# A change to a kernel

A Trainium2 kernel in raw Bass. Each change is traced through the code before it is run; then its result is given, and at the end why.

## The inputs

From the reference program:

~~~python
kernel_name = 'mk_decoder_preln_d1_seqx_r8_9339b6'
~~~

The reference program's inputs, by name, type and shape:

~~~text
x: float32 [16, 256, 128]
ctx_768: float32 [16, 1601, 96]
L0_attn_w_q: float32 [128, 128]
L0_attn_b_q: float32 [128]
L0_attn_w_k: float32 [128, 128]
L0_attn_b_k: float32 [128]
L0_attn_w_v: float32 [128, 128]
L0_attn_b_v: float32 [128]
L0_attn_w_out: float32 [128, 128]
L0_attn_b_out: float32 [128]
L0_xattn_Wq: float32 [128, 1024]
L0_xattn_Wk: float32 [96, 1024]
L0_xattn_Wv: float32 [96, 1024]
L0_xattn_Wo: float32 [1024, 128]
L0_xattn_bo: float32 [128]
L0_ffn_attention_mask: float32 [4, 1, 512, 512]
L0_ffn_position_ids: int32 [4, 512]
L0_ffn_router_w: float32 [128, 1]
L0_ffn_router_b: float32 [1]
L0_ffn_wq: float32 [128, 128]
L0_ffn_wk: float32 [128, 128]
L0_ffn_wv: float32 [128, 128]
L0_ffn_wo: float32 [128, 128]
L0_ffn_w1: float32 [128, 512]
L0_ffn_w2: float32 [512, 128]
L0_ffn_ln1: float32 [128]
L0_ffn_ln2: float32 [128]
~~~

## The kernel

This version passes the check below. Parts that the changes do not touch are left out, as marked.

~~~python
from collections import namedtuple
from contextlib import ExitStack
import numpy as np
import concourse.bass as bass
from concourse import mybir
F32 = mybir.dt.float32
BF16 = mybir.dt.bfloat16
F16 = mybir.dt.float16
I32 = mybir.dt.int32
ALU = mybir.AluOpType
ACT = mybir.ActivationFunctionType
AX_X = mybir.AxisListType.X
AX_XY = mybir.AxisListType.XY
P = 128
B, S, D = 16, 256, 128
T = S // P
NC, DC = 1601, 96
H, DH = 16, 64
KT = 13
KP = -(-NC // KT)
KFULL = NC - (KP - 1) * KT
EVEN_ROWS = KP // 16 * 16
HP = H // 2
QD = 4
MC = H * DC // P
QC = MC // QD
W2 = 2 * S
TILES = HP * KT
TOTAL = B * TILES
LAST_PAIRS = TOTAL // 2 - 4
F = 512
FH, FD = 16, 8
CAP = S // 8
NSEL = CAP - 1
MB, MS = 4, 512
NG = B // 4
LN_EPS, RMS_EPS = 1e-5, 1e-6
ROPE_BASE = 10000.0
PRING = 10
ERING = 12
AV_LAG = 8
ROUND_LAG = 2
LO_LAG = 4
NQ = 4
NKEY = KT * KP // NQ
EARLY = 4
SA_SCALE = float(D) ** -0.5
TURN = (6.28125, 0.00193500518798828125, 3.0199159819560e-07)
MAGIC = 1.5 * 2.0 ** 23
REST = 2.0 ** -6
KEEP = 1.0 - REST
SHIFT = 6
EXPONENT = 0x7F800000
SHIFT_ROW = 4096.0
LEAST = -3.0e38
PI = 3.1415925
Step = namedtuple("Step", "kind a i")
def self_attention(b):
    return [(k, b) for k in ("ln_stats0", "ln0", "sa_t", "sa_qk", "sa_v", "sa_s", "sa_turn", "sa_o",
                             "ln_stats1", "sa_n2", "sa_f")]
def chosen(gq):
    kinds = ((1, "c_gather"), (0, "c_rs1"), (0, "c_ra1"), (1, "c_turn"), (1, "c_qkm"), (0, "c_rope"), (1, "c_val"),
             (1, "c_tqk"), (0, "c_keys"), (1, "c_sc"), (1, "c_texp"), (0, "c_den"), (1, "c_att"), (1, "c_tatt"),
             (1, "c_po"), (0, "c_rs2"), (0, "c_ra2"), (1, "c_thid"), (1, "c_up"), (1, "c_down"))
    return [(u, (k, gq)) for u, k in kinds] + [(1, ("c_scat", gq, b4)) for b4 in range(4)]
SA_PLACES = (4, 6, 8, 10, 30, 32, 56)
SEL_PLACE = 34
TURN_PLACES = (58, 60, 62, 64)
SIGMA_PLACE = 71
CHOSEN_PLACES = (82, 84, 86, 88, 90, 97)
Q_LEAD, MAX_LEAD, ROW_LEAD = 38, 35, 9
FIRST_HEADS = ((2, 4, 0, 6, 8), (4, 8, 7, 19, 20), (8, 12, 20, 40, 43), (12, 16, 43, 66, 69))
def beside_plan():
    at = {}
    for gq in range(NG - 1):
        places = iter([TILES * b + k for b in range(4 * gq + 4, 4 * gq + 8) for k in CHOSEN_PLACES])
        n = 0
        for uses_bank, step in chosen(gq):
            n = next(p for p in places if p > n) if uses_bank else n + 1
            at.setdefault(n // TILES, []).append((n % TILES, step))
    return at
def transposes_of(b):
    return [("ctx_t", b, part, t0, min(t0 + 7, KT)) for part in range(2) for t0 in (0, 7)]
def context_of(b):
    return [(k, b, x) for k in ("ctx_hi", "ctx_lo") for x in range(2)]
def spread(steps, first, last):
    return [(first + k * (last - first + 1) // len(steps), step) for k, step in enumerate(steps)]
def maximum(n, ht):
    return [("diff", n, ht), ("base", n, ht), ("fold", n, ht)]
def ahead(n):
    if n == 0:
        todo = [(max(KT * hp - Q_LEAD, 5 * hp - 5), ("q", n, hp)) for hp in range(2, HP)]
        groups = FIRST_HEADS
    else:
        todo = [(KT * hp - Q_LEAD, ("q", n, hp)) for hp in range(HP)]
# ... lines 96 to 102 left out
def plan(b, beside):
    n = b + 1
    todo = [(k, step) for k, step in ahead(b) if k >= 0]
    if b >= 1:
        after = AV_LAG + KT + 5
# ... lines 108 to 110 left out
    if b == 0:
        todo += [(k, ("gm", q, part)) for k, (q, part) in enumerate(((0, 2), (0, 3), (1, 2), (1, 3)))]
# ... lines 113 to 131 left out
    turns = transposes_of(0)
# ... lines 133 to 139 left out
    groups, todo = beside_plan(), []
# ... lines 141 to 159 left out
        done = n - AV_LAG - (KT - 1)
        if done >= 2 and (done - 2) % KT == 0:
            out.append(("norm", (done - 2) // KT))
        for late, step in ((1, ("turn_u", 0)), (3, ("turn_u", 1)), (5, ("proj",))):
# ... lines 164 to 176 left out
SPARE = {
    "sa_t": "sa_xT", "sa_qk": "sa_k", "sa_v": "sa_vp", "sa_s": "sa_ex", "sa_turn": "sa_exT", "sa_o": "sa_x1",
    "sa_f": "x2_lo", "wvo": "crow", "ctx_t": "ct", "q": "q_lo", "placemax": "pm_hi", "turn_u": "ut", "proj": "pj_x",
# ... lines 180 to 185 left out
    def __init__(self, eng):
        self.eng, self.seen = eng, {}
    def wait_ge(self, sem, value):
        if self.seen.get(id(sem), 0) < value:
            self.eng.wait_ge(sem, value)
            self.seen[id(sem)] = value
def build(nc, a, out):
    with ExitStack() as ctx:
        def sb(name, shape, dt=F32, until=ctx):
            return until.enter_context(nc.sbuf_tensor(name, shape, dt))
        sems = {}
        def sg(name):
            if name not in sems:
                sems[name] = ctx.enter_context(nc.semaphore(name))
            return sems[name]
        pe, act, dve, pool, sp = nc.tensor, nc.scalar, nc.vector, nc.gpsimd, nc.sync
        PS = ctx.enter_context(nc.psum_tensor("PS", [P, 8, 512], F32))
        ident = sb("ident", [P, P])
# ... lines 204 to 213 left out
        wvo = sb("wvo", [P, P])
        cols = sb("cols", [P, 3])
        xbo = sb("xbo", [P, P])
        crow = sb("crow", [P, P])
# ... lines 218 to 226 left out
        posi = sb("posi", [P, MB, T], I32)
        msk = sb("msk", [P, MB, T, S])
        X = sb("X", [P, B * T, D])
        XW = D + 1 + FD
        X3 = sb("X3", [P, 4, T, XW])
        GT = sb("GT", [P, 4, T, CAP])
        stats = sb("stats", [P, 3, T, 6])
        mv = sb("mv", [P, 3, T, 2])
        rstd = sb("rstd", [P, 3, T])
        junk = sb("junk", [P, 8, S], BF16)
        cnt = sb("cnt", [P, 2, 3, T])
        wraw = sb("wraw", [P, 2, T])
        keep = sb("keep", [P, 2, T])
        rank = sb("rank", [P, 2, T])
        posf = sb("posf", [P, MB * T])
        ang = sb("ang", [P, MB * T, FD // 2])
        turns = sb("turns", [P, MB * T, FD // 2])
        trig = sb("trig", [P, MB, T, 2, FD // 2])
        XS = sb("XS", [P, XW])
# ... lines 246 to 248 left out
        ss = sb("ss", [P, 2])
# ... lines 250 to 252 left out
        QK = sb("QK", [P, 2, FH, 2, FD // 2])
        QR = sb("QR", [P, 2, FH, 2, FD // 2])
        rt = sb("rt", [P, 2, 2 * FH, FD // 2])
        fqkT = sb("fqkT", [P, 2, P])
        VX = sb("VX", [P, 4, FH // 4, 32])
        KX = sb("KX", [P, 4, FH, CAP])
        SC = sb("SC", [P, FH, CAP])
        fmx = sb("fmx", [P, FH])
        fden = sb("fden", [P, FH])
        ON = sb("ON", [P, FH, FD])
        oT = sb("oT", [P, P])
        XA = sb("XA", [P, D])
        hn2T = sb("hn2T", [P, P])
        GTt = sb("GTt", [P, T, 4 * CAP])
        spread_keys = KX[:, :, :, :].rearrange("p b h k -> p b (h k)")
        HT = spread_keys[:, 0, :].rearrange("p (f n) -> p f n", n=P)
        eT = spread_keys[:, 1, :].rearrange("p (h q) -> p h q", q=P)
        hn4 = spread_keys[:, 2, :].rearrange("p (b r k) -> p b r k", b=4, r=4)
        GS = spread_keys[:, 3, 0:T * P].rearrange("p (t q) -> p t q", q=P)
        X2T = sb("X2T", [P, 2, 2, S], BF16)
        G = sb("G", [P, 2, H, DC], BF16)
        M = sb("M", [P, MC, D])
        rden_u = sb("rden_u", [P, 2, 4])
# ... lines 276 to 280 left out
        AH = sb("AH", [DC + 1, H * S], F16)
        AL = sb("AL", [DC, H * S], F16)
        KD = [sb(f"KD{i}", [DC, 2 * NKEY], F16) for i in range(2)]
# ... lines 284 to 286 left out
        sigma = sb("sigma", [P, 4])
        u_scale = sb("u_scale", [P, 4])
        U = [sb(f"U{i}", [P, 4, DC + 1]) for i in range(2)]
        Un = [sb(f"Un{i}", [P, T, 4, DC]) for i in range(2)]
        UT = sb("UT", [P, T, QC, P])
# ... lines 292 to 299 left out
        den = sb("den", [P, T])
        rden = sb("rden", [P, T])
# ... lines 302 to 312 left out
        PF = sb("PF", [KP, PRING, W2])
        EH = sb("EH", [KP, ERING, W2], F16)
        EL = sb("EL", [KP, ERING, W2], F16)
# ... lines 316 to 320 left out
        GM_BANKS = ((2, 3, 6, 6), (4, 5, 6, 6))
        HEAD_BANKS = (7, 6, 0, 1)
        TAIL_BANKS = (0, 1, 2, 3, 4, 6, 7)
        LAST_TURN = ("turn_u", B - 1, QD - 1, 1)
        LAST_SUMS = B * HP - 1
        G2 = G[:, :, :, :].rearrange("p w (j e) c -> p w e j c", e=2)
        M_CHUNKS = [of for m in range(HP // 2)
                    for of in (((2 * m, 0),), ((2 * m, P), (2 * m + 1, -64)), ((2 * m + 1, 64),))]
        CONST_IDENT, CONST_TURNS, CONST_ALL = 5, 12, 28
        HALVES = (slice(0, 7), slice(7, KT))
        BUSY = {("sa_t", 0): 8, ("sa_qk", 0): 1, ("sa_turn", 0): 3, ("sa_o", 0): 2,
# ... lines 332 to 344 left out
        M_PLACED = {}
# ... lines 346 to 349 left out
        def rounded(p):
            if p >= LAST_PAIRS:
                return sg("eh_act"), p - LAST_PAIRS + LAST_PAIRS // 4 + 1
            return (sg("eh_act"), p // 4 + 1) if p % 4 == 0 else (sg("eh_dve"), p // 4 * 3 + p % 4)
        def lowered(p):
            return (sg("lo_dve"), p - LAST_PAIRS + 1) if p >= LAST_PAIRS else (sg("lo_pool"), p + 1)
        def bank_of(s):
            k = spare_place[(s.kind, *s.a)]
            if k < head_upto:
                return HEAD_BANKS[k % 4]
            if (s.kind, *s.a) == LAST_TURN:
                return 2
            return 7 if k < tail_from else TAIL_BANKS[(k - tail_from) % 7]
        def left(s):
            return sg(SPARE[s.kind]), s.i * (T if s.kind == "sel_row" else 1)
        def last_of_head(bank):
            return left([s for k, s in enumerate(spare[:head_upto]) if HEAD_BANKS[k % 4] == bank][-1])
        def freed(s):
            k = spare_place[(s.kind, *s.a)]
            if k == head_upto:
                return last_of_head(7)
            if (s.kind, *s.a) == LAST_TURN:
                return sg("relu"), len(fold_of)
            before = k - 4 if k < head_upto else k - 1 if k < tail_from else k - 7
            if before < 0 or tail_from <= k < tail_from + 6:
                return None
            if k == tail_from + 6:
                before = tail_from - 1
            return left(spare[before])
        def base_bank(b, ht):
            return 4 if b == 0 and ht < 2 * T and ht % 2 else 0
        fold_of = {s.a: s.i for s in order if s.kind == "fold"}
        def tensor_program():
            w = Waits(pe)
            def bank_free(s):
                k = spare_place[(s.kind, *s.a)]
                if tail_from <= k < tail_from + 6:
                    w.wait_ge(sg("un_last"), 1)
                    w.wait_ge(sg("relu"), len(fold_of))
                    w.wait_ge(sg("fold"), len(fold_of))
                    w.wait_ge(sg("ex"), TOTAL)
                elif freed(s):
                    w.wait_ge(*freed(s))
                return bank_of(s)
            w.wait_ge(sg("const"), CONST_IDENT)
            wide = identb[:, :].rearrange("p (o c) -> p o c", o=1).to_broadcast([P, 4, P])
            def keep_busy(*step):
                bank = 6 if step == ("placemax", 0, 0, 2) else 5
                for _ in range(BUSY.get(step, 0)):
                    pe.matmul(PS[:, bank, :], identb[:, :], wide, start=True, stop=True)
            for s in order:
# ... lines 401 to 473 left out
                elif k == "proj":
                    b, qd = s.a
                    last = (b, qd) == (B - 1, QD - 1)
                    w.wait_ge(sg("ut"), T * i - 1)
                    kb = bank_of(s) if last else bank_free(s)
                    w.wait_ge(sg("m_done"), 2 * (qd // 2 + 1))
                    for t in range(T):
                        if t == T - 1:
                            w.wait_ge(sg("ut_last" if last else "ut"), 1 if last else T * i)
                        for c in range(QC):
                            m = pe.matmul(PS[:, kb, t * D:(t + 1) * D], UT[:, t, c, :], M[:, qd * QC + c, :],
                                          start=(c == 0), stop=(c == QC - 1))
# ... lines 486 to 512 left out
                elif k == "sigma":
                    w.wait_ge(sg("cmx"), i)
                    kb = bank_free(s)
                    pe.transpose(PS[:, kb, 0:KP], cmx[:, :].to_broadcast([KP, P]),
                                 ident[0:KP, 0:KP]).then_inc(sg("sg_mm"), 1)
                elif k == "sa_t":
                    w.wait_ge(sg("xn"), i)
# ... lines 520 to 711 left out
        def scalar_program():
# ... lines 713 to 720 left out
            for s in order:
# ... lines 722 to 755 left out
                elif k == "turn_u" and (k, *s.a) != LAST_TURN:
                    b, qd, t = s.a
                    w.wait_ge(sg("ut_mm"), i)
                    w.wait_ge(sg("pj_mm"), b * QD + qd)
                    act.activation(UT[:, t, :, :], PS[:, bank_of(s), 0:QC * P].rearrange("p (c q) -> p c q", q=P),
                                   ACT.Copy, scale=u_scale[:, b % 4:b % 4 + 1]).then_inc(sg("ut"), 1)
# ... lines 762 to 829 left out
                elif k == "gm" and s.a[1] < 2:
# ... lines 831 to 833 left out
                    act.activation(G2[:, 0, even, 4 * q:4 * q + 4, :], g, ACT.Copy,
                                   scale=DH ** -0.5).then_inc(sg("g_hi"), 1)
                elif k == "trig":
                    w.wait_ge(sg("trig_step"), 12)
# ... lines 838 to 875 left out
        def vector_program():
            w = Waits(dve)
            dve.memset(wvd[:, :, :], 0.0).then_inc(sg("wvd_zero"), 1)
            def normalize(which, b, dst_of, done):
                w.wait_ge(sg(f"ln_rstd{which}"), b + 1)
                for t in range(T):
                    m = dve.tensor_scalar(dst_of(t), X[:, T * b + t, :], mv[:, which, t, 0:1],
                                          rstd[:, which, t:t + 1], ALU.subtract, ALU.mult)
                m.then_inc(sg(done), 1)
            for s in order:
                k, i = s.kind, s.i
# ... lines 887 to 925 left out
                elif k == "norm" and s.a[0] == LAST_SUMS:
# ... lines 927 to 930 left out
                    dve.reciprocal(rden_u[:, x % 2, :], sums[:, :, DC]).then_inc(sg("ur_last"), 1)
                    w.wait_ge(sg("ur_last"), 1)
                    w.wait_ge(sg("ut_mm"), T * (B * QD - 2))
                    dve.tensor_tensor(
                        Un[1][:, :, 2:4, :].rearrange("p t h c -> p h t c"),
# ... lines 936 to 938 left out
                elif k == "norm":
                    x, = s.a
                    w.wait_ge(sg("u"), x + 1)
                    if x >= 2:
                        w.wait_ge(sg("un"), x - 1)
                    dve.reciprocal(rden_u[:, x % 2, :], U[x % 2][:, :, DC]).then_inc(sg("u_r"), 1)
                elif (k, *s.a) == LAST_TURN:
                    b, qd, t = s.a
                    w.wait_ge(sg("ut_mm"), i)
                    w.wait_ge(sg("pj_mm"), b * QD + qd)
                    dve.tensor_scalar(UT[:, t, :, :], PS[:, bank_of(s), 0:QC * P].rearrange("p (c q) -> p c q", q=P),
                                      u_scale[:, b % 4:b % 4 + 1], None, ALU.mult).then_inc(sg("ut_last"), 1)
                elif k == "proj":
                    b, qd = s.a
                    w.wait_ge(sg("pj_mm"), i)
                    w.wait_ge(sg("bo_added"), b + 1)
                    w.wait_ge(sg("pj_x"), i - 1)
                    dve.tensor_tensor(X[:, T * b:T * b + T, :], PS[:, bank_of(s), 0:T * D].rearrange("p (t d) -> p t d", d=D),
                                      X[:, T * b:T * b + T, :], ALU.add).then_inc(sg("pj_x"), 1)
                elif k == "ctx_scale" and s.a[0] == 0:
                    w.wait_ge(sg("sigma"), 1)
                    dve.tensor_scalar(Cf[:, :, :], Cf[:, :, :], sigma[0:KP, 0:1], None,
                                      ALU.mult).then_inc(sg("c_scaled"), 1)
# ... lines 962 to 966 left out
                elif k == "sigma":
# ... lines 968 to 970 left out
                    w.wait_ge(sg("sg_mm"), i)
                    dve.tensor_reduce(e, PS[:, bank_of(s), 0:KP], AX_X, ALU.max).then_inc(sg("sg_max"), 1)
                    w.wait_ge(sg("sg_max"), i)
                    dve.tensor_scalar(e, e, 2.0 ** -60, None, ALU.max).then_inc(sg("sg_step"), 1)
                    w.wait_ge(sg("sg_step"), 3 * i - 2)
                    dve.tensor_scalar(e.bitcast(I32), e.bitcast(I32), EXPONENT, None, ALU.bitwise_and).then_inc(sg("sg_step"), 1)
                    w.wait_ge(sg("sg_step"), 3 * i - 1)
                    dve.tensor_scalar(inverse.bitcast(I32), e.bitcast(I32), -1.0, float((254 + SHIFT + 6) << 23), ALU.mult,
                                      ALU.add).then_inc(sg("sg_step"), 1)
                    w.wait_ge(sg("sg_step"), 3 * i)
                    dve.tensor_scalar(u_scale[:, j:j + 1], top[:, j:j + 1], 2.0 ** -SHIFT, None,
                                      ALU.mult).then_inc(sg("sigma"), 1)
                elif k == "ctx_lo":
                    b, x = s.a
# ... lines 985 to 991 left out
                elif k in ("ln_stats0", "ln_stats1", "ln_stats2"):
# ... lines 993 to 1004 left out
                    m.then_inc(sg(f"ln_stats{which}"), 1)
                    w.wait_ge(sg(f"ln_stats{which}"), i)
                    for t in range(T):
                        m = dve.bn_aggr(mv[:, which, t, :], stats[:, which, t, :])
                    m.then_inc(sg(f"ln_mv{which}"), 1)
                elif k == "ln0":
                    b, = s.a
# ... lines 1012 to 1023 left out
                elif k == "sa_o":
                    b, = s.a
                    w.wait_ge(sg("sa_ex"), i)
                    dve.reciprocal(rden[:, :], den[:, :]).then_inc(sg("sa_rden"), 1)
                    w.wait_ge(sg("sa_o_mm"), i)
                    w.wait_ge(sg("sa_xc"), i)
                    w.wait_ge(sg("sa_rden"), i)
# ... lines 1031 to 1050 left out
                    dve.tensor_tensor(crow[:, :], PS[:, bank_of(s), P:2 * P], brow[:, :], ALU.add).then_inc(sg("crow"), 1)
                elif k == "gm":
# ... lines 1053 to 1061 left out
                    else:
                        w.wait_ge(sg("m_mm"), 2 * q + even + 1)
                        c0 = (2 * q + even) * QC
                        dve.tensor_copy(M[:, c0:c0 + QC, :], PS[:, bank, 0:QC * P].rearrange(
                            "p (c d) -> p c d", d=P)).then_inc(sg("m_done"), 1)
                elif k == "trig":
                    n, f = MB * T, FD // 2
                    step = 0
                    w.wait_ge(sg("in_pos"), 16)
                    w.wait_ge(sg("const"), CONST_TURNS)
                    dve.tensor_copy(posf[:, :], posi[:, :, :].rearrange("p b t -> p (b t)")).then_inc(sg("trig_step"), 1)
                    w.wait_ge(sg("trig_step"), 1)
                    dve.tensor_tensor(ang[:, :, :], posf[:, :].rearrange("p (n o) -> p n o", o=1).to_broadcast([P, n, f]),
                                      inv_freq[:, :].rearrange("p (o f) -> p o f", o=1).to_broadcast([P, n, f]),
                                      ALU.mult).then_inc(sg("trig_step"), 1)
                    w.wait_ge(sg("trig_step"), 2)
                    dve.tensor_scalar(turns[:, :, :], ang[:, :, :], float(1 / (2 * np.pi)), MAGIC, ALU.mult,
                                      ALU.add).then_inc(sg("trig_step"), 1)
                    w.wait_ge(sg("trig_step"), 3)
                    dve.tensor_scalar(turns[:, :, :], turns[:, :, :], -MAGIC, None, ALU.add).then_inc(sg("trig_step"), 1)
                    for j, part in enumerate(TURN):
                        w.wait_ge(sg("trig_step"), 4 + j)
                        dve.scalar_tensor_tensor(out=ang[:, :, :], in0=turns[:, :, :], scalar=-part, in1=ang[:, :, :],
                                                 op0=ALU.mult, op1=ALU.add).then_inc(sg("trig_step"), 1)
                    tr = trig[:, :, :, :, :].rearrange("p b t w f -> p (b t) w f")
                    w.wait_ge(sg("trig_step"), 7)
                    dve.tensor_scalar(tr[:, :, 0, :], ang[:, :, :], float(np.pi / 2), None,
                                      ALU.add).then_inc(sg("trig_step"), 1)
                    w.wait_ge(sg("trig_step"), 8)
                    dve.tensor_scalar(turns[:, :, :], tr[:, :, 0, :], PI, -2 * np.pi, ALU.is_gt,
                                      ALU.mult).then_inc(sg("trig_step"), 1)
                    w.wait_ge(sg("trig_step"), 9)
                    dve.tensor_tensor(tr[:, :, 0, :], tr[:, :, 0, :], turns[:, :, :], ALU.add).then_inc(sg("trig_step"), 1)
                    w.wait_ge(sg("trig_step"), 10)
                    dve.tensor_scalar(tr[:, :, 0, :], tr[:, :, 0, :], -PI, PI, ALU.max, ALU.min).then_inc(sg("trig_step"), 1)
                    dve.tensor_scalar(tr[:, :, 1, :], ang[:, :, :], -PI, PI, ALU.max, ALU.min).then_inc(sg("trig_step"), 1)
                elif k == "sel_w":
# ... lines 1099 to 1110 left out
                    m.then_inc(sg("wraw"), 1)
                    w.wait_ge(sg("wraw"), i)
# ... lines 1113 to 1129 left out
                elif k == "sel_rank":
# ... lines 1131 to 1134 left out
                    dve.tensor_scalar(keep[:, j, :], cnt[:, j, 1, :], NSEL + 0.5, None,
                                      ALU.is_gt).then_inc(sg("sel_keep"), 1)
                    w.wait_ge(sg("sel_keep"), i)
# ... lines 1138 to 1172 left out
                elif k == "c_rope":
# ... lines 1174 to 1182 left out
                    dve.tensor_tensor(rt[:, 1, :, :], src[:, :, 0, :], si, ALU.mult).then_inc(sg("c_rt"), 1)
                    w.wait_ge(sg("c_rt"), i)
                    dve.tensor_tensor(dst[:, :, 0, :], dst[:, :, 0, :], rt[:, 0, :, :], ALU.subtract)
                    dve.tensor_tensor(dst[:, :, 1, :], dst[:, :, 1, :], rt[:, 1, :, :], ALU.add).then_inc(sg("c_rope"), 1)
                elif k == "c_val":
                    w.wait_ge(sg("cv_mm"), i)
# ... lines 1189 to 1200 left out
                elif k == "c_sc":
                    w.wait_ge(sg("csc_mm"), i)
                    w.wait_ge(sg("const"), CONST_ALL)
                    dve.scalar_tensor_tensor(
# ... lines 1205 to 1208 left out
                        op0=ALU.mult, op1=ALU.add).then_inc(sg("c_sc0"), 1)
                    w.wait_ge(sg("c_sc0"), i)
                    dve.tensor_reduce(fmx[:, :], SC[:, :, 0:NSEL], AX_X, ALU.max).then_inc(sg("c_fmx"), 1)
                    w.wait_ge(sg("c_fmx"), i)
                    dve.tensor_tensor(SC[:, :, 0:NSEL], SC[:, :, 0:NSEL],
                                      fmx[:, :].rearrange("p (h o) -> p h o", o=1).to_broadcast([P, FH, NSEL]),
                                      ALU.subtract).then_inc(sg("c_scs"), 1)
                elif k == "c_den":
                    w.wait_ge(sg("c_exp"), i)
                    dve.tensor_reduce(fden[:, :], SC[:, :, 0:NSEL], AX_X, ALU.add).then_inc(sg("c_d0"), 1)
                    w.wait_ge(sg("c_d0"), i)
                    dve.reciprocal(fden[:, :], fden[:, :]).then_inc(sg("c_den"), 1)
                elif k == "c_att":
                    w.wait_ge(sg("cat_mm"), i)
# ... lines 1223 to 1245 left out
        def pool_program():
            w = Waits(pool)
            made = 0
            def const(*made_now):
                nonlocal made
                for ins in made_now:
                    made += 1
                    ins.then_inc(sg("const"), 1)
            def const_ready():
                w.wait_ge(sg("const"), made)
            def rsqrt(dst, var, n, scale, eps, eps_done, done, i):
                pool.tensor_scalar(dst, var, scale, eps, ALU.mult, ALU.add).then_inc(sg(eps_done), 1)
                w.wait_ge(sg(eps_done), i)
                pool.tensor_tensor(dst, dst, minus_half[:, 0:n], ALU.pow).then_inc(sg(done), 1)
            for t in (ident, identb):
                const(pool.memset(t[:, :], 0.0))
# ... lines 1262 to 1268 left out
            for s in order:
# ... lines 1270 to 1302 left out
                elif k in ("ln_stats0", "ln_stats1", "ln_stats2"):
                    which = int(k[-1])
                    w.wait_ge(sg(f"ln_mv{which}"), i)
                    rsqrt(rstd[:, which, :], mv[:, which, :, 1], T, 1.0, LN_EPS, f"ln_eps{which}", f"ln_rstd{which}", i)
                elif k == "lo" and s.a[0] < LAST_PAIRS:
# ... lines 1308 to 1347 left out
                elif k in ("c_rs1", "c_rs2"):
                    n = int(k[-1])
                    w.wait_ge(sg(f"c_ss{n}"), i)
                    rsqrt(ss[:, n - 1:n], ss[:, n - 1:n], 1, 1.0 / D, RMS_EPS, f"c_eps{n}", f"c_rms{n}", i)
# ... lines 1352 to 1357 left out
            def row(name):
                return a[name].rearrange("(o n) -> o n", o=1).to_broadcast([P, a[name].shape[0]])
            def load_x(b):
                sp.dma_start(X4[:, b, :, :], x_dram[:, b, :, :]).then_inc(sg(f"in_x{min(b, 2)}"), 16)
            def load_context(b):
                c, upto = a["ctx_768"], (KP - 1) * KT
                if b >= 1:
                    w.wait_ge(sg("c_split"), 2 * b)
                whole = c[b, 0:upto, :].rearrange("(p t) d -> p t d", t=KT)
                for ps in (slice(0, EVEN_ROWS), slice(EVEN_ROWS, KP - 1)):
                    sp.dma_start(Cf[ps, :, :], whole[ps, :, :]).then_inc(sg("in_ctx"), 16)
                sp.dma_start(Cf[KP - 1:KP, 0:KFULL, :],
                             c[b, upto:NC, :].rearrange("(o t) d -> o t d", o=1)).then_inc(sg("in_ctx"), 16)
                sp.dma_start(Cf[KP - 1:KP, KFULL:KT, :],
                             c[b, NC - (KT - KFULL):NC, :].rearrange("(o t) d -> o t d", o=1)).then_inc(sg("in_ctx"), 16)
# ... lines 1373 to 1429 left out
_NAMES = {
# ... lines 1431 to 1437 left out
_TRANSPOSED = {
# ... lines 1439 to 1441 left out
def kernel(**inputs):
# ... lines 1443 to 1446 left out
    for names, flip in ((_NAMES, False), (_TRANSPOSED, True)):
        for name, source in names.items():
# ... lines 1449 to 1451 left out
            aps[name] = nc.dram_tensor(f"in_{name}", v.shape, mybir.dt.from_np(v.dtype), kind="ExternalInput").ap()
    out = nc.dram_tensor("out_x", (B, S, D), F32, kind="ExternalOutput").ap()
# ... lines 1454 to 1457 left out
~~~

## The check

Each version is built for the chip and then run in the instruction-level simulator with its race detector on. The run must end, and the outputs must be finite and agree with the reference within bounds. A version can fail by a data race, a semaphore race, a deadlock, NaN or inf, wrong values, a read of memory that it has not written, or a refusal by the build. The simulator fills memory that was never written with NaN and refuses most reads of bytes that still belong to an earlier tile.

## Change 1, to the kernel above

~~~diff
--- before.py
+++ after.py
@@ -109,6 +109,7 @@
                  (SEL_PLACE + 1, ("sel_count", b - 1, 0)), (SEL_PLACE + 3, ("sel_count", b - 1, 1)),
                  (SEL_PLACE + 10, ("sel_rank", b - 1))]
     if b == 0:
+        todo += [(5, ("mtop",))] + [(10 + 4 * qd, ("msplit", qd)) for qd in range(QD)]
         todo += [(k, ("gm", q, part)) for k, (q, part) in enumerate(((0, 2), (0, 3), (1, 2), (1, 3)))]
         todo += [(9, ("ln_stats0", 1)), (12, ("ln0", 1))]
         todo += [(10 + 4 * x, ("load_x", x)) for x in range(2, B)] + [(72, ("load_rest",))]
@@ -176,7 +177,7 @@
     return steps
 SPARE = {
     "sa_t": "sa_xT", "sa_qk": "sa_k", "sa_v": "sa_vp", "sa_s": "sa_ex", "sa_turn": "sa_exT", "sa_o": "sa_x1",
-    "sa_f": "x2_lo", "wvo": "crow", "ctx_t": "ct", "q": "q_lo", "placemax": "pm_hi", "turn_u": "ut", "proj": "pj_x",
+    "sa_f": "x2_lo", "wvo": "crow", "ctx_t": "ct", "q": "q_lo", "placemax": "pm_hi", "turn_u": "ut_lo", "mtop": "mt_max", "proj": "pj_x",
     "sigma": "sg_max",
     "sel_row": "sel_cnt", "c_gather": "cg_mr", "c_turn": "c_mrT", "c_qkm": "c_qk", "c_val": "c_vx", "c_tqk": "c_fqk",
     "c_sc": "c_sc0", "c_texp": "c_eT", "c_att": "c_on", "c_tatt": "c_oT", "c_po": "c_xa", "c_thid": "c_gs",
@@ -266,12 +267,13 @@
         GTt = sb("GTt", [P, T, 4 * CAP])
         spread_keys = KX[:, :, :, :].rearrange("p b h k -> p b (h k)")
         HT = spread_keys[:, 0, :].rearrange("p (f n) -> p f n", n=P)
+        MF = spread_keys[:, 0:3, :].rearrange("p b n -> p (b n)").rearrange("p (c d) -> p c d", d=D)
         eT = spread_keys[:, 1, :].rearrange("p (h q) -> p h q", q=P)
         hn4 = spread_keys[:, 2, :].rearrange("p (b r k) -> p b r k", b=4, r=4)
         GS = spread_keys[:, 3, 0:T * P].rearrange("p (t q) -> p t q", q=P)
         X2T = sb("X2T", [P, 2, 2, S], BF16)
         G = sb("G", [P, 2, H, DC], BF16)
-        M = sb("M", [P, MC, D])
+        M = sb("M", [P, 2, MC, D], F16)
         rden_u = sb("rden_u", [P, 2, 4])
         Cf = sb("Cf", [KP, KT, DC])
         Ch = [sb(f"Ch{i}", [KP, KT, DC + 1], F16) for i in range(2)]
@@ -286,9 +288,14 @@
         top = sb("top", [P, 4])
         sigma = sb("sigma", [P, 4])
         u_scale = sb("u_scale", [P, 4])
+        mmx = sb("mmx", [P, 1])
+        mtop = sb("mtop", [P, 1])
+        mscale = sb("mscale", [P, 1])
+        mback = sb("mback", [P, 1])
+        pscale = sb("pscale", [P, 4])
         U = [sb(f"U{i}", [P, 4, DC + 1]) for i in range(2)]
         Un = [sb(f"Un{i}", [P, T, 4, DC]) for i in range(2)]
-        UT = sb("UT", [P, T, QC, P])
+        UT = sb("UT", [P, 2, T, QC, P], F16)
         pmax = sb("pmax", [P, 2, H * T])
         mh = sb("mh", [H * T, P], F16)
         xn = sb("xn", [P, T, D])
@@ -473,16 +480,16 @@
                     m.then_inc(sg("q_mm"), 1)
                 elif k == "proj":
                     b, qd = s.a
-                    last = (b, qd) == (B - 1, QD - 1)
-                    w.wait_ge(sg("ut"), T * i - 1)
-                    kb = bank_of(s) if last else bank_free(s)
-                    w.wait_ge(sg("m_done"), 2 * (qd // 2 + 1))
-                    for t in range(T):
-                        if t == T - 1:
-                            w.wait_ge(sg("ut_last" if last else "ut"), 1 if last else T * i)
+                    w.wait_ge(sg("ut_lo"), T * i - 1)
+                    kb = bank_of(s) if (b, qd) == (B - 1, QD - 1) else bank_free(s)
+                    w.wait_ge(sg("m_split"), qd + 1)
+                    for t in range(T):
+                        w.wait_ge(sg("ut_lo"), T * i - 1 + t)
                         for c in range(QC):
-                            m = pe.matmul(PS[:, kb, t * D:(t + 1) * D], UT[:, t, c, :], M[:, qd * QC + c, :],
-                                          start=(c == 0), stop=(c == QC - 1))
+                            for u, part in ((0, 0), (0, 1), (1, 0)):
+                                m = pe.matmul(PS[:, kb, t * D:(t + 1) * D], UT[:, u, t, c, :],
+                                              M[:, part, qd * QC + c, :], start=(c + u + part == 0),
+                                              stop=(c == QC - 1 and u == 1))
                     m.then_inc(sg("pj_mm"), 1)
                 elif k == "turn_u":
                     b, qd, t = s.a
@@ -515,6 +522,10 @@
                     kb = bank_free(s)
                     pe.transpose(PS[:, kb, 0:KP], cmx[:, :].to_broadcast([KP, P]),
                                  ident[0:KP, 0:KP]).then_inc(sg("sg_mm"), 1)
+                elif k == "mtop":
+                    w.wait_ge(sg("mmx"), 1)
+                    kb = bank_free(s)
+                    pe.transpose(PS[:, kb, 0:P], mmx[:, :].to_broadcast([P, P]), ident[:, :]).then_inc(sg("mt_mm"), 1)
                 elif k == "sa_t":
                     w.wait_ge(sg("xn"), i)
                     w.wait_ge(sg("const"), CONST_IDENT)
@@ -753,12 +764,12 @@
                     if i > 2:
                         w.wait_ge(sg("fold"), i - 2)
                     act.activation(over[:, i % 2, :, :], PS[:, 2:4, 0:NKEY], ACT.Relu).then_inc(sg("relu"), 1)
-                elif k == "turn_u" and (k, *s.a) != LAST_TURN:
+                elif k == "turn_u":
                     b, qd, t = s.a
                     w.wait_ge(sg("ut_mm"), i)
                     w.wait_ge(sg("pj_mm"), b * QD + qd)
-                    act.activation(UT[:, t, :, :], PS[:, bank_of(s), 0:QC * P].rearrange("p (c q) -> p c q", q=P),
-                                   ACT.Copy, scale=u_scale[:, b % 4:b % 4 + 1]).then_inc(sg("ut"), 1)
+                    act.activation(UT[:, 0, t, :, :], PS[:, bank_of(s), 0:QC * P].rearrange("p (c q) -> p c q", q=P),
+                                   ACT.Copy).then_inc(sg("ut"), 1)
                 elif k == "q":
                     b, hp = s.a
                     w.wait_ge(sg("q_mm"), i)
@@ -833,8 +844,13 @@
                     g = PS[:, GM_BANKS[q][even], :].rearrange("p (h c) -> p h c", c=P)[:, :, 0:DC]
                     act.activation(G2[:, 0, even, 4 * q:4 * q + 4, :], g, ACT.Copy,
                                    scale=DH ** -0.5).then_inc(sg("g_hi"), 1)
+                elif k == "msplit":
+                    qd, = s.a
+                    cs = slice(qd * QC, qd * QC + QC)
+                    w.wait_ge(sg("m_scale"), 1)
+                    act.activation(M[:, 0, cs, :], MF[:, cs, :], ACT.Copy, scale=mscale[:, :]).then_inc(sg("m_hi"), 1)
                 elif k == "trig":
-                    w.wait_ge(sg("trig_step"), 12)
+                    w.wait_ge(sg("trig_in"), 1)
                     act.activation(trig[:, :, :, :, :], trig[:, :, :, :, :], ACT.Sin).then_inc(sg("trig"), 1)
                 elif k == "c_gather":
                     w.wait_ge(sg("cg_mm"), i)
@@ -876,12 +892,24 @@
         def vector_program():
             w = Waits(dve)
             dve.memset(wvd[:, :, :], 0.0).then_inc(sg("wvd_zero"), 1)
+            own = 0
+            def own_step():
+                nonlocal own
+                own += 1
+                return sg("dve_step"), 1
+            def own_steps():
+                return sg("dve_step"), own
             def normalize(which, b, dst_of, done):
                 w.wait_ge(sg(f"ln_rstd{which}"), b + 1)
                 for t in range(T):
                     m = dve.tensor_scalar(dst_of(t), X[:, T * b + t, :], mv[:, which, t, 0:1],
                                           rstd[:, which, t:t + 1], ALU.subtract, ALU.mult)
                 m.then_inc(sg(done), 1)
+            def scale_sums(b):
+                w.wait_ge(sg("sigma"), b + 1)
+                w.wait_ge(sg("m_scale"), 1)
+                dve.tensor_scalar(pscale[:, b % 4:b % 4 + 1], mback[:, :], u_scale[:, b % 4:b % 4 + 1], None,
+                                  ALU.mult).then_inc(sg("p_scale"), 1)
             for s in order:
                 k, i = s.kind, s.i
                 if k == "round" and s.a[0] % 4 and s.a[0] < LAST_PAIRS:
@@ -928,8 +956,8 @@
                     sums = PS[:, 6, 0:4 * (DC + 1)].rearrange("p (q c) -> p q c", c=DC + 1)
                     w.wait_ge(sg("av"), TOTAL)
                     w.wait_ge(sg("un"), x - 1)
-                    dve.reciprocal(rden_u[:, x % 2, :], sums[:, :, DC]).then_inc(sg("ur_last"), 1)
-                    w.wait_ge(sg("ur_last"), 1)
+                    dve.reciprocal(rden_u[:, x % 2, :], sums[:, :, DC]).then_inc(*own_step())
+                    w.wait_ge(*own_steps())
                     w.wait_ge(sg("ut_mm"), T * (B * QD - 2))
                     dve.tensor_tensor(
                         Un[1][:, :, 2:4, :].rearrange("p t h c -> p h t c"),
@@ -942,19 +970,47 @@
                     if x >= 2:
                         w.wait_ge(sg("un"), x - 1)
                     dve.reciprocal(rden_u[:, x % 2, :], U[x % 2][:, :, DC]).then_inc(sg("u_r"), 1)
-                elif (k, *s.a) == LAST_TURN:
+                elif k == "turn_u":
                     b, qd, t = s.a
-                    w.wait_ge(sg("ut_mm"), i)
+                    w.wait_ge(sg("ut"), i)
                     w.wait_ge(sg("pj_mm"), b * QD + qd)
-                    dve.tensor_scalar(UT[:, t, :, :], PS[:, bank_of(s), 0:QC * P].rearrange("p (c q) -> p c q", q=P),
-                                      u_scale[:, b % 4:b % 4 + 1], None, ALU.mult).then_inc(sg("ut_last"), 1)
+                    dve.tensor_tensor(UT[:, 1, t, :, :],
+                                      PS[:, bank_of(s), 0:QC * P].rearrange("p (c q) -> p c q", q=P),
+                                      UT[:, 0, t, :, :], ALU.subtract).then_inc(sg("ut_lo"), 1)
+                elif k == "mtop":
+                    w.wait_ge(sg("m_done"), 4)
+                    dve.tensor_reduce(mmx[:, :], MF[:, :, :], AX_XY, ALU.max,
+                                      apply_absolute_value=True).then_inc(sg("mmx"), 1)
+                    w.wait_ge(sg("mt_mm"), 1)
+                    dve.tensor_reduce(mtop[:, :], PS[:, bank_of(s), 0:P], AX_X, ALU.max).then_inc(sg("mt_max"), 1)
+                    w.wait_ge(sg("mt_max"), 1)
+                    dve.tensor_scalar(mtop[:, :], mtop[:, :], 2.0 ** -60, None, ALU.max).then_inc(*own_step())
+                    w.wait_ge(*own_steps())
+                    dve.tensor_scalar(mtop[:, :].bitcast(I32), mtop[:, :].bitcast(I32), EXPONENT, None,
+                                      ALU.bitwise_and).then_inc(*own_step())
+                    w.wait_ge(*own_steps())
+                    dve.tensor_scalar(mscale[:, :].bitcast(I32), mtop[:, :].bitcast(I32), -1.0,
+                                      float((254 + SHIFT + 6) << 23), ALU.mult, ALU.add).then_inc(*own_step())
+                    dve.tensor_scalar(mback[:, :], mtop[:, :], 2.0 ** -(SHIFT + 6), None,
+                                      ALU.mult).then_inc(sg("m_scale"), 1)
+                elif k == "msplit":
+                    qd, = s.a
+                    cs = slice(qd * QC, qd * QC + QC)
+                    w.wait_ge(sg("m_hi"), qd + 1)
+                    dve.scalar_tensor_tensor(out=M[:, 1, cs, :], in0=MF[:, cs, :], scalar=mscale[:, :], in1=M[:, 0, cs, :],
+                                             op0=ALU.mult, op1=ALU.subtract).then_inc(sg("m_split"), 1)
+                    if qd == 0:
+                        scale_sums(0)
                 elif k == "proj":
                     b, qd = s.a
                     w.wait_ge(sg("pj_mm"), i)
                     w.wait_ge(sg("bo_added"), b + 1)
                     w.wait_ge(sg("pj_x"), i - 1)
-                    dve.tensor_tensor(X[:, T * b:T * b + T, :], PS[:, bank_of(s), 0:T * D].rearrange("p (t d) -> p t d", d=D),
-                                      X[:, T * b:T * b + T, :], ALU.add).then_inc(sg("pj_x"), 1)
+                    w.wait_ge(sg("p_scale"), b + 1)
+                    dve.scalar_tensor_tensor(out=X[:, T * b:T * b + T, :],
+                                             in0=PS[:, bank_of(s), 0:T * D].rearrange("p (t d) -> p t d", d=D),
+                                             scalar=pscale[:, b % 4:b % 4 + 1], in1=X[:, T * b:T * b + T, :],
+                                             op0=ALU.mult, op1=ALU.add).then_inc(sg("pj_x"), 1)
                 elif k == "ctx_scale" and s.a[0] == 0:
                     w.wait_ge(sg("sigma"), 1)
                     dve.tensor_scalar(Cf[:, :, :], Cf[:, :, :], sigma[0:KP, 0:1], None,
@@ -971,15 +1027,17 @@
                     w.wait_ge(sg("sg_mm"), i)
                     dve.tensor_reduce(e, PS[:, bank_of(s), 0:KP], AX_X, ALU.max).then_inc(sg("sg_max"), 1)
                     w.wait_ge(sg("sg_max"), i)
-                    dve.tensor_scalar(e, e, 2.0 ** -60, None, ALU.max).then_inc(sg("sg_step"), 1)
-                    w.wait_ge(sg("sg_step"), 3 * i - 2)
-                    dve.tensor_scalar(e.bitcast(I32), e.bitcast(I32), EXPONENT, None, ALU.bitwise_and).then_inc(sg("sg_step"), 1)
-                    w.wait_ge(sg("sg_step"), 3 * i - 1)
+                    dve.tensor_scalar(e, e, 2.0 ** -60, None, ALU.max).then_inc(*own_step())
+                    w.wait_ge(*own_steps())
+                    dve.tensor_scalar(e.bitcast(I32), e.bitcast(I32), EXPONENT, None, ALU.bitwise_and).then_inc(*own_step())
+                    w.wait_ge(*own_steps())
                     dve.tensor_scalar(inverse.bitcast(I32), e.bitcast(I32), -1.0, float((254 + SHIFT + 6) << 23), ALU.mult,
-                                      ALU.add).then_inc(sg("sg_step"), 1)
-                    w.wait_ge(sg("sg_step"), 3 * i)
+                                      ALU.add).then_inc(*own_step())
+                    w.wait_ge(*own_steps())
                     dve.tensor_scalar(u_scale[:, j:j + 1], top[:, j:j + 1], 2.0 ** -SHIFT, None,
                                       ALU.mult).then_inc(sg("sigma"), 1)
+                    if b >= 1:
+                        scale_sums(b)
                 elif k == "ctx_lo":
                     b, x = s.a
                     w.wait_ge(sg("c_hi"), 2 * b + x + 1)
@@ -1002,8 +1060,8 @@
                         w.wait_ge(sg("x3"), i - 1)
                     for t in range(T):
                         m = dve.bn_stats(stats[:, which, t, :], X[:, T * b + t, :])
-                    m.then_inc(sg(f"ln_stats{which}"), 1)
-                    w.wait_ge(sg(f"ln_stats{which}"), i)
+                    m.then_inc(*own_step())
+                    w.wait_ge(*own_steps())
                     for t in range(T):
                         m = dve.bn_aggr(mv[:, which, t, :], stats[:, which, t, :])
                     m.then_inc(sg(f"ln_mv{which}"), 1)
@@ -1024,10 +1082,10 @@
                 elif k == "sa_o":
                     b, = s.a
                     w.wait_ge(sg("sa_ex"), i)
-                    dve.reciprocal(rden[:, :], den[:, :]).then_inc(sg("sa_rden"), 1)
+                    dve.reciprocal(rden[:, :], den[:, :]).then_inc(*own_step())
                     w.wait_ge(sg("sa_o_mm"), i)
                     w.wait_ge(sg("sa_xc"), i)
-                    w.wait_ge(sg("sa_rden"), i)
+                    w.wait_ge(*own_steps())
                     for t in range(T):
                         m = dve.scalar_tensor_tensor(out=X[:, T * b + t, :], in0=PS[:, bank_of(s), t * P:(t + 1) * P],
                                                      scalar=rden[:, t:t + 1], in1=X[:, T * b + t, :],
@@ -1062,39 +1120,38 @@
                     else:
                         w.wait_ge(sg("m_mm"), 2 * q + even + 1)
                         c0 = (2 * q + even) * QC
-                        dve.tensor_copy(M[:, c0:c0 + QC, :], PS[:, bank, 0:QC * P].rearrange(
+                        dve.tensor_copy(MF[:, c0:c0 + QC, :], PS[:, bank, 0:QC * P].rearrange(
                             "p (c d) -> p c d", d=P)).then_inc(sg("m_done"), 1)
                 elif k == "trig":
                     n, f = MB * T, FD // 2
-                    step = 0
                     w.wait_ge(sg("in_pos"), 16)
                     w.wait_ge(sg("const"), CONST_TURNS)
-                    dve.tensor_copy(posf[:, :], posi[:, :, :].rearrange("p b t -> p (b t)")).then_inc(sg("trig_step"), 1)
-                    w.wait_ge(sg("trig_step"), 1)
+                    dve.tensor_copy(posf[:, :], posi[:, :, :].rearrange("p b t -> p (b t)")).then_inc(*own_step())
+                    w.wait_ge(*own_steps())
                     dve.tensor_tensor(ang[:, :, :], posf[:, :].rearrange("p (n o) -> p n o", o=1).to_broadcast([P, n, f]),
                                       inv_freq[:, :].rearrange("p (o f) -> p o f", o=1).to_broadcast([P, n, f]),
-                                      ALU.mult).then_inc(sg("trig_step"), 1)
-                    w.wait_ge(sg("trig_step"), 2)
+                                      ALU.mult).then_inc(*own_step())
+                    w.wait_ge(*own_steps())
                     dve.tensor_scalar(turns[:, :, :], ang[:, :, :], float(1 / (2 * np.pi)), MAGIC, ALU.mult,
-                                      ALU.add).then_inc(sg("trig_step"), 1)
-                    w.wait_ge(sg("trig_step"), 3)
-                    dve.tensor_scalar(turns[:, :, :], turns[:, :, :], -MAGIC, None, ALU.add).then_inc(sg("trig_step"), 1)
+                                      ALU.add).then_inc(*own_step())
+                    w.wait_ge(*own_steps())
+                    dve.tensor_scalar(turns[:, :, :], turns[:, :, :], -MAGIC, None, ALU.add).then_inc(*own_step())
                     for j, part in enumerate(TURN):
-                        w.wait_ge(sg("trig_step"), 4 + j)
+                        w.wait_ge(*own_steps())
                         dve.scalar_tensor_tensor(out=ang[:, :, :], in0=turns[:, :, :], scalar=-part, in1=ang[:, :, :],
-                                                 op0=ALU.mult, op1=ALU.add).then_inc(sg("trig_step"), 1)
+                                                 op0=ALU.mult, op1=ALU.add).then_inc(*own_step())
                     tr = trig[:, :, :, :, :].rearrange("p b t w f -> p (b t) w f")
-                    w.wait_ge(sg("trig_step"), 7)
+                    w.wait_ge(*own_steps())
                     dve.tensor_scalar(tr[:, :, 0, :], ang[:, :, :], float(np.pi / 2), None,
-                                      ALU.add).then_inc(sg("trig_step"), 1)
-                    w.wait_ge(sg("trig_step"), 8)
+                                      ALU.add).then_inc(*own_step())
+                    w.wait_ge(*own_steps())
                     dve.tensor_scalar(turns[:, :, :], tr[:, :, 0, :], PI, -2 * np.pi, ALU.is_gt,
-                                      ALU.mult).then_inc(sg("trig_step"), 1)
-                    w.wait_ge(sg("trig_step"), 9)
-                    dve.tensor_tensor(tr[:, :, 0, :], tr[:, :, 0, :], turns[:, :, :], ALU.add).then_inc(sg("trig_step"), 1)
-                    w.wait_ge(sg("trig_step"), 10)
-                    dve.tensor_scalar(tr[:, :, 0, :], tr[:, :, 0, :], -PI, PI, ALU.max, ALU.min).then_inc(sg("trig_step"), 1)
-                    dve.tensor_scalar(tr[:, :, 1, :], ang[:, :, :], -PI, PI, ALU.max, ALU.min).then_inc(sg("trig_step"), 1)
+                                      ALU.mult).then_inc(*own_step())
+                    w.wait_ge(*own_steps())
+                    dve.tensor_tensor(tr[:, :, 0, :], tr[:, :, 0, :], turns[:, :, :], ALU.add).then_inc(*own_step())
+                    w.wait_ge(*own_steps())
+                    dve.tensor_scalar(tr[:, :, 0, :], tr[:, :, 0, :], -PI, PI, ALU.max, ALU.min).then_inc(*own_step())
+                    dve.tensor_scalar(tr[:, :, 1, :], ang[:, :, :], -PI, PI, ALU.max, ALU.min).then_inc(sg("trig_in"), 1)
                 elif k == "sel_w":
                     b, = s.a
                     j = b % 4
@@ -1108,8 +1165,8 @@
                         m = dve.tensor_tensor_reduce(out=junk[:, 6 + t, 0:D], in0=X3[:, j, t, 0:D], in1=rwr[:, :],
                                                      scale=1.0, scalar=0.0, op0=ALU.mult, op1=ALU.add,
                                                      accum_out=wraw[:, b % 2, t:t + 1])
-                    m.then_inc(sg("wraw"), 1)
-                    w.wait_ge(sg("wraw"), i)
+                    m.then_inc(*own_step())
+                    w.wait_ge(*own_steps())
                     dve.tensor_copy(X3[:, j, :, D + 1:XW], trig[:, min(b, MB - 1), :, :, :].rearrange(
                         "p t w f -> p t (w f)"))
                     dve.tensor_scalar(X3[:, j, :, D], wraw[:, b % 2, :], rbc[:, 0:1], None,
@@ -1133,8 +1190,8 @@
                     w.wait_ge(sg("sel_cnt"), T * i)
                     dve.tensor_tensor(rank[:, j, :], cnt[:, j, 0, :], cnt[:, j, 2, :], ALU.add)
                     dve.tensor_scalar(keep[:, j, :], cnt[:, j, 1, :], NSEL + 0.5, None,
-                                      ALU.is_gt).then_inc(sg("sel_keep"), 1)
-                    w.wait_ge(sg("sel_keep"), i)
+                                      ALU.is_gt).then_inc(*own_step())
+                    w.wait_ge(*own_steps())
                     if b >= 4:
                         w.wait_ge(sg("cq_mm"), b // 4)
                         w.wait_ge(sg("cg_gtt"), b // 4)
@@ -1180,8 +1237,8 @@
                     dve.tensor_tensor(dst[:, :, 0, :], src[:, :, 0, :], co, ALU.mult)
                     dve.tensor_tensor(dst[:, :, 1, :], src[:, :, 1, :], co, ALU.mult)
                     dve.tensor_tensor(rt[:, 0, :, :], src[:, :, 1, :], si, ALU.mult)
-                    dve.tensor_tensor(rt[:, 1, :, :], src[:, :, 0, :], si, ALU.mult).then_inc(sg("c_rt"), 1)
-                    w.wait_ge(sg("c_rt"), i)
+                    dve.tensor_tensor(rt[:, 1, :, :], src[:, :, 0, :], si, ALU.mult).then_inc(*own_step())
+                    w.wait_ge(*own_steps())
                     dve.tensor_tensor(dst[:, :, 0, :], dst[:, :, 0, :], rt[:, 0, :, :], ALU.subtract)
                     dve.tensor_tensor(dst[:, :, 1, :], dst[:, :, 1, :], rt[:, 1, :, :], ALU.add).then_inc(sg("c_rope"), 1)
                 elif k == "c_val":
@@ -1208,15 +1265,15 @@
                         in1=msel[:, 0:NSEL].rearrange("p (o k) -> p o k", o=1).to_broadcast([P, FH, NSEL]),
                         op0=ALU.mult, op1=ALU.add).then_inc(sg("c_sc0"), 1)
                     w.wait_ge(sg("c_sc0"), i)
-                    dve.tensor_reduce(fmx[:, :], SC[:, :, 0:NSEL], AX_X, ALU.max).then_inc(sg("c_fmx"), 1)
-                    w.wait_ge(sg("c_fmx"), i)
+                    dve.tensor_reduce(fmx[:, :], SC[:, :, 0:NSEL], AX_X, ALU.max).then_inc(*own_step())
+                    w.wait_ge(*own_steps())
                     dve.tensor_tensor(SC[:, :, 0:NSEL], SC[:, :, 0:NSEL],
                                       fmx[:, :].rearrange("p (h o) -> p h o", o=1).to_broadcast([P, FH, NSEL]),
                                       ALU.subtract).then_inc(sg("c_scs"), 1)
                 elif k == "c_den":
                     w.wait_ge(sg("c_exp"), i)
-                    dve.tensor_reduce(fden[:, :], SC[:, :, 0:NSEL], AX_X, ALU.add).then_inc(sg("c_d0"), 1)
-                    w.wait_ge(sg("c_d0"), i)
+                    dve.tensor_reduce(fden[:, :], SC[:, :, 0:NSEL], AX_X, ALU.add).then_inc(*own_step())
+                    w.wait_ge(*own_steps())
                     dve.reciprocal(fden[:, :], fden[:, :]).then_inc(sg("c_den"), 1)
                 elif k == "c_att":
                     w.wait_ge(sg("cat_mm"), i)
@@ -1253,9 +1310,12 @@
                     ins.then_inc(sg("const"), 1)
             def const_ready():
                 w.wait_ge(sg("const"), made)
-            def rsqrt(dst, var, n, scale, eps, eps_done, done, i):
-                pool.tensor_scalar(dst, var, scale, eps, ALU.mult, ALU.add).then_inc(sg(eps_done), 1)
-                w.wait_ge(sg(eps_done), i)
+            roots = 0
+            def rsqrt(dst, var, n, scale, eps, done):
+                nonlocal roots
+                roots += 1
+                pool.tensor_scalar(dst, var, scale, eps, ALU.mult, ALU.add).then_inc(sg("pool_eps"), 1)
+                w.wait_ge(sg("pool_eps"), roots)
                 pool.tensor_tensor(dst, dst, minus_half[:, 0:n], ALU.pow).then_inc(sg(done), 1)
             for t in (ident, identb):
                 const(pool.memset(t[:, :], 0.0))
@@ -1303,7 +1363,7 @@
                 elif k in ("ln_stats0", "ln_stats1", "ln_stats2"):
                     which = int(k[-1])
                     w.wait_ge(sg(f"ln_mv{which}"), i)
-                    rsqrt(rstd[:, which, :], mv[:, which, :, 1], T, 1.0, LN_EPS, f"ln_eps{which}", f"ln_rstd{which}", i)
+                    rsqrt(rstd[:, which, :], mv[:, which, :, 1], T, 1.0, LN_EPS, f"ln_rstd{which}")
                 elif k == "lo" and s.a[0] < LAST_PAIRS:
                     n = 2 * s.a[0] + 1
                     f, r = n % PRING, n % ERING
@@ -1348,7 +1408,7 @@
                 elif k in ("c_rs1", "c_rs2"):
                     n = int(k[-1])
                     w.wait_ge(sg(f"c_ss{n}"), i)
-                    rsqrt(ss[:, n - 1:n], ss[:, n - 1:n], 1, 1.0 / D, RMS_EPS, f"c_eps{n}", f"c_rms{n}", i)
+                    rsqrt(ss[:, n - 1:n], ss[:, n - 1:n], 1, 1.0 / D, RMS_EPS, f"c_rms{n}")
                 elif k == "c_turn":
                     w.wait_ge(sg("c_hnT"), i)
                     pool.tensor_copy(hn4[:, :, :, :], hnT[:, :].rearrange("p (b o k) -> p b o k", o=1, k=32)
~~~

### Trace

1. The diff, in order.
- `plan`: `("mtop",)` at place 5 of batch 0, `("msplit", qd)` at 10, 14, 18, 22.
- `SPARE`: `turn_u` is now left by `ut_lo`; `mtop` is new, left by `mt_max`.
- Buffers: `MF` is a view of `KX` rows 0 to 2; `M` is F16 `[P,2,12,128]`; `UT` is F16 `[P,2,2,3,128]`; `mmx`, `mtop`, `mscale`, `mback`, `pscale` are new.
- TensorE: `proj` makes three products per chunk; `mtop` transposes `mmx`.
- ScalarE: `turn_u` covers every turn, unscaled; `msplit` is new; `trig` waits on `trig_in`.
- VectorE: counter `dve_step` replaces many step semaphores; `turn_u` low half, `mtop`, `msplit`, `scale_sums`, scaled `proj`; `gm` writes `MF`.
- Pool: `pool_eps` replaces the eps semaphores.

2. Shapes and space. MC = 16·96/128 = 12, QC = 3. `MF` takes 3·512 = 1536 floats = 12·128, which fits. `M` was 12·128·4 = 6144 bytes per partition and is 2·12·128·2 = 6144. `UT` was 2·3·128·4 = 3072 and is 2·2·3·128·2 = 3072. The new columns are 4·4 + 16 = 32 bytes before padding. Growth is negligible. Among the printed names more semaphores go than come: 18 removed, 11 added.

3. Who writes `MF` before it is read? `gm` parts 2 and 3 for q = 0, 1 write `MF[:, c0:c0+QC]` with c0 = 0, 3, 6, 9, all 12 chunks, each incrementing `m_done`. They sit at places 0 to 3, and `mtop` at 5 waits `m_done` 4. The read is covered.

4. Does `MF` collide with `KX`, `HT`, `eT` or `hn4`? The chosen-row steps are planned by `beside_plan` from batch 4 on. `MF` is last read at place 22 of batch 0, by ScalarE (`m_hi`, awaited by VectorE) and then by VectorE itself. Pool's `hn4` write waits `c_hnT`, a result of a chain that begins with `c_gather` and its batch 4 bank turns, downstream of VectorE's batch 0 work. A start-up write of `KX` is not printed; but `HT`, `eT`, `hn4` already overwrite those rows in each group, so keys must be rewritten in full per group rather than kept as zeros from start-up. No printed line contradicts the aliasing.

5. `mtop` by hand. VectorE reduces `MF` to `mmx` and increments `mmx`; TensorE waits it, takes a spare bank and transposes a broadcast `[P,P]`, incrementing `mt_mm`; VectorE waits 1, reduces into `mtop`, increments `mt_max`, which is also the bank's release, value i = 1. Then max, mask and the inverse are each separated by `own_step`/`own_steps`. `mscale` and `mback` both read the masked `mtop` and do not depend on each other. The handshake has no cycle. `head_upto` and `tail_from` are computed in lines left out; a shift by one moves spare indices and bounds alike if they are found by position.

6. Does ScalarE read `mscale` too early, since `m_scale` hangs on the following instruction, `mback`? The Trainium skill's VectorE page says a next op does not start until the pipe empties, with the warning that this is no visibility fence for a same-engine read-after-write, and that an unheld op can start earlier. Here the reader is another engine, waiting on the later instruction of an in-order queue that the PSUM page calls strict FIFO. The kernel relies on that form in `normalize`, where only the last t increments and TensorE consumes both halves. `trig_in` has the same form, on the second of two clamps. Accepted on that ground.

7. The numbers. For largest |M| with exponent k, bits are (127+k)<<23; (254+12)<<23 minus that is (139−k)<<23, or 2^(12−k). Scaled |M| is below 2^13, within fp16. `mback` = 2^(k−12) undoes it. `turn_u` drops `u_scale`, and `pscale = mback · u_scale` puts it back in `proj`. Un is an average of scaled context and its undo is top·2^-6, so its size should be about 2^7, safe in fp16. Hi plus lo leaves only the lo·lo product out, about 2^-22 relative. Values hold.

8. `proj` accumulation. For c = 0 the pairs (u, part) are (0,0), (0,1), (1,0): `start` only on the first, `stop` only at c = 2 with u = 1, the ninth. The t = 0 group has closed before t = 1's start clears the bank's written-bits. The PSUM page says such a clear touches bits, not data, so t = 0's sums stay.

9. `turn_u` traced. For i = 1: ScalarE waits `ut_mm` 1, writes hi, `ut` = 1; VectorE waits `ut` 1, reads the same PSUM bank and hi, writes lo, `ut_lo` = 1. The two engines never read the bank together. TensorE's `proj` i = 1 waits `ut_lo` 1, then 2. Middle, b = 8, qd = 0, t = 0: i = 65; both engines wait `pj_mm` 32 before rewriting `UT`. Last: i = 128, `ut` 128, `proj` i = 64 waits `ut_lo` 127 and 128. The dropped `ut_last` is replaced by that 128. The bank is released on `ut_lo`, after the later reader.

10. Can `proj` or `scale_sums` hang? `msplit` 0 at place 10 calls `scale_sums(0)`, waiting `sigma` 1 from VectorE itself. `ctx_scale` for batch 0 needs `sigma` 1 before scores exist, so it belongs to the head. `p_scale` becomes 1 there; `sigma` for batch 1 gives 2, and so on to 16. `m_scale` is long met by then. `proj` waits b+1, in that order. The first norm comes at n = 8+12+2 = 22, so `proj` 0 is behind `msplit` 0; `m_split` reaches 4 in place 22. The `b` in the sigma branch comes from lines left out (968 to 970).

11. `pscale` slot reuse: batch 4 overwrites slot 0 late in batch 2, on the engine that read it in batch 0's `proj`, and that engine has since waited for that `proj` through `w.wait_ge(sg("pj_x"), i - 1)` in batch 1's `proj`. Its `u_scale` input is awaited through `sigma` b+1, `mback` through `m_scale`.

12. `dve_step`: only VectorE increments it, and every wait takes the running total, so no other increment can meet a wait. In `sa_o` the wait still follows the reciprocal before `rden` is used. `rsqrt` counts `roots` for Pool alone. Printed waits on removed names, `trig_step` 12 and `ut_last`, are changed too; ones in omitted lines cannot be seen.

13. Operand legality: `proj` on VectorE has one PSUM tensor input, and so does the low half; F16 outputs go to SBUF. `[P,1]` scalars are fp32. TensorE gets F16 on both sides.

14. Weighing: no printed line gives a certain fault. The riskiest new access is `MF` over `KX`, closed by its last read at place 22 of batch 0 against key work from batch 4; next is the two-engine read of the `turn_u` bank, closed by `w.wait_ge(sg("ut"), i)` and the `ut_lo` release. The residual risk is in omitted lines. The forecast is that it passes.

Verdict before the run: it passes the check (chance of passing: 80 in 100).

### Result

The version passed the check.

## Why change 1 passed

A near version deadlocked:

~~~text
DeadlockException: Deadlock detected!
simulate(): machine quiescent with 47 timeline(s) still parked — deadlock:
  core 0 I-30112: parked on SemWait { wait: SyncWait { sync_type: semaphore, id: 180, ant_name: Some("cte_mm"), wait_mode: sem_ge_imm, wait_value: Some(1), wait_reg: None }, receive_overhead_ns: 8 }
  core 0 I-37335: parked on SemWait { wait: SyncWait { sync_type: semaphore, id: 134, ant_name: Some("base_mm"), wait_mode: sem_ge_imm, wait_value: Some(198), wait_reg: None }, receive_overhead_ns: 7 }
[cut]
~~~

From that version to this one (the hunks that bear on the fault; 14 others are left out):

~~~diff
--- before.py
+++ after.py
@@ -1213,6 +1264,6 @@
                         scalar=float(FD) ** -0.5,
                         in1=msel[:, 0:NSEL].rearrange("p (o k) -> p o k", o=1).to_broadcast([P, FH, NSEL]),
-                        op0=ALU.mult, op1=ALU.add).then_inc(*own_step())
-                    w.wait_ge(*own_steps())
+                        op0=ALU.mult, op1=ALU.add).then_inc(sg("c_sc0"), 1)
+                    w.wait_ge(sg("c_sc0"), i)
                     dve.tensor_reduce(fmx[:, :], SC[:, :, 0:NSEL], AX_X, ALU.max).then_inc(*own_step())
                     w.wait_ge(*own_steps())
~~~

The pass shows that the printed bank handshakes and values hold under the check. The easiest place to break is the move to `dve_step`: a semaphore that looks private to VectorE may also be a bank's release. `c_sc0` is one: `SPARE` has `"c_sc": "c_sc0"`, and `freed` makes the next spare user wait `left(spare[before])`. This version keeps `op0=ALU.mult, op1=ALU.add).then_inc(sg("c_sc0"), 1)` and its wait, while it renames `c_fmx` just below.

The near version counted that instruction on `dve_step`, so none of the printed lines raised `c_sc0`. The wait that `bank_free` puts on TensorE for the spare user after the first `c_sc` is then never met. The message fits: a wait for `cte_mm` at 1 (by its name the transpose of `c_texp`, which follows `c_sc` in `chosen`) and one for `base_mm` at 198 are starved. TensorE's own parked wait is in the cut part, so naming it is likely, not shown.

The rule comes from the code: a name in `SPARE` that a later spare user waits for must be incremented once the bank's last read is done. `turn_u` obeys it too: `SPARE` moves to `ut_lo`, which VectorE raises after its later read.

The trace in hindsight. Step 9 decided most of what was traced: it followed `ut_lo` from the last reader to the bank release.

There is a gap in step 12: it checked that every wait on `dve_step` takes the running total and that printed waits on removed names changed, but it did not test those names against `SPARE`. That lookup would have caught the near version's fault.

The recounts agree: 18 names out and 11 in, 12 chunks, turns 65 and 128, the first norm at 22.

Steps 4, 5 and 10 rested partly on left-out lines: other `KX` writes, `head_upto`, and the sigma branch's `b`. The pass settles these doubts in the simulator; on a chip they are not run. Step 6's early-read doubt also stays open there.

To carry over. When private step semaphores are merged into one counter, look up each replaced name in tables that fetch semaphores by name, such as `SPARE`. A name that also releases a bank must keep its own increment after the bank's last read.
